# A change to a kernel

A Trainium2 kernel in Tile. Each change is traced through the code before it is run; then its result is given, and at the end why.

## The inputs

The reference program's inputs, by name, type and shape:

~~~text
x: float32 [2, 1024, 256]
cond_2048: float32 [2, 512]
cond_1024: float32 [2, 256]
mask_BxS_ik0: int32 [2, 1024]
mask_BxS_ff1: float32 [2, 1024]
L0_cond_ln_g: float32 [256]
L0_cond_ln_b: float32 [256]
L0_cond_ada_w: float32 [768, 512]
L0_cond_ada_b: float32 [768]
L0_cond_in_proj_w: float32 [1024, 256]
L0_cond_conv_w: float32 [512, 4]
L0_cond_conv_b: float32 [512]
L0_cond_x_proj_w: float32 [96, 512]
L0_cond_dt_proj_w: float32 [512, 64]
L0_cond_dt_proj_b: float32 [512]
L0_cond_A_log: float32 [512, 16]
L0_cond_D_param: float32 [512]
L0_cond_out_proj_w: float32 [256, 512]
L1_cond_norm1_g: float32 [256]
L1_cond_norm1_b: float32 [256]
L1_cond_norm2_g: float32 [256]
L1_cond_norm2_b: float32 [256]
L1_cond_Wx: float32 [512, 256]
L1_cond_bx: float32 [512]
L1_cond_Wz: float32 [512, 256]
L1_cond_bz: float32 [512]
L1_cond_Wf: float32 [256, 512]
L1_cond_bf: float32 [256]
L1_cond_Wada: float32 [768, 512]
L1_cond_bada: float32 [768]
L1_cond_Wc1: float32 [512, 512]
L1_cond_bc1: float32 [512]
L1_cond_Wc2: float32 [512, 512]
L1_cond_bc2: float32 [512]
L1_cond_Wdbc1: float32 [96, 512]
L1_cond_Wdt1: float32 [512, 64]
L1_cond_bdt1: float32 [512]
L1_cond_Alog1: float32 [512, 16]
L1_cond_Dp1: float32 [512]
L1_cond_Wdbc2: float32 [96, 512]
L1_cond_Wdt2: float32 [512, 64]
L1_cond_bdt2: float32 [512]
L1_cond_Alog2: float32 [512, 16]
L1_cond_Dp2: float32 [512]
L2_cond_norm_scale: float32 [256]
L2_cond_norm_bias: float32 [256]
L2_cond_Wq: float32 [256, 256]
L2_cond_bq: float32 [256]
L2_cond_Wk: float32 [256, 256]
L2_cond_bk: float32 [256]
L2_cond_Wv: float32 [256, 256]
L2_cond_bv: float32 [256]
L2_cond_film_emb_W: float32 [512, 512]
L2_cond_film_emb_b: float32 [512]
L2_cond_film_norm_scale: float32 [256]
L2_cond_film_norm_bias: float32 [256]
L2_cond_film_out_W: float32 [256, 256]
L2_cond_film_out_b: float32 [256]
L3_cond_norm_w: float32 [256]
L3_cond_norm_b: float32 [256]
L3_cond_q_w: float32 [256, 256]
L3_cond_q_b: float32 [256]
L3_cond_k_w: float32 [256, 256]
L3_cond_k_b: float32 [256]
L3_cond_v_w: float32 [256, 256]
L3_cond_v_b: float32 [256]
L3_cond_emb_w: float32 [512, 512]
L3_cond_emb_b: float32 [512]
L3_cond_sb_norm_w: float32 [256]
L3_cond_sb_norm_b: float32 [256]
L3_cond_out_w: float32 [256, 256]
L3_cond_out_b: float32 [256]
~~~

## The kernel

This version passes the check below. Parts that the changes do not touch are left out, as marked.

~~~python
from contextlib import ExitStack
import concourse.bass as bass
import concourse.tile as tile
from concourse import mybir
from concourse._compat import with_exitstack
from concourse.bass import ts
from concourse.bass_utils import run_bass_kernel_spmd
from concourse.masks import make_identity
F32 = mybir.dt.float32
I32 = mybir.dt.int32
AF = mybir.ActivationFunctionType
ALU = mybir.AluOpType
AX = mybir.AxisListType
B, T, D, DI, N, R = 2, 1024, 256, 512, 16, 64
H, DH = 16, 16
P = 128
NT = T // P
NS, DS = 4, 32
# ... lines 19 to 24 stand in the diff
    ("ln_g0", 2), ("ln_b0", 2), ("ada_b0", 4), ("conv_w", 16), ("conv_b", 4),
    ("dt_b0", 4), ("D0", 4), ("Alog0", 64),
    ("n2g", 2), ("n2b", 2), ("bx", 4), ("bz", 4), ("bc1", 4), ("bc2", 4),
    ("dt_b1", 4), ("dt_b2", 4), ("D1", 4), ("D2", 4), ("Alog1", 64), ("Alog2", 64),
    ("ng2", 2), ("nb2", 2), ("bk2", 2), ("emb_b2", 4), ("fg2", 2), ("fb2", 2),
    ("ng3", 2), ("nb3", 2), ("bq3", 4), ("bk3", 4), ("emb_b3", 4), ("fg3", 2), ("fb3", 2),
    ("mask3", 16),
):
    _COLS[_name] = (_NCOLS, _n)
    _NCOLS += _n
_ROWS = {n: i for i, n in enumerate(("bf1", "bq2", "bv2", "bo2", "bv3", "bo3"))}
@with_exitstack
def kernel_body(ctx: ExitStack, tc: tile.TileContext, a: dict, out: bass.AP):
    nc = tc.nc
# ... lines 39 to 45 stand in the diff
    home = [act]
    def abuf(shape=(P, T), dtype=F32):
        return home[0].tile(list(shape), dtype, tag="act", name="act_t")
    wides = []
    def wide(tag="wide"):
        bufs = {"dA": 2, "ys": 1, "wide": 3}[tag]
        return wides[-1].tile([P, T], F32, tag=tag, name=f"{tag}_t", bufs=bufs)
    def bank():
        return psC.tile([P, 512], F32, tag="bank", name="bank_t")
    def hb():
# ... lines 56 to 61 stand in the diff
    nc.sync.dma_start(cT, a["condT"])
    mcol_i = const.tile([P, B * NT], I32, tag="mcol_i", name="mcol_i")
    nc.sync.dma_start(mcol_i, a["mask_i_cols"])
    ident = const.tile([P, P], F32, tag="ident", name="ident")
    make_identity(nc, ident)
    ones = const.tile([1, P], F32, tag="ones", name="ones")
    nc.gpsimd.memset(ones, 1.0)
    eps = const.tile([P, 1], F32, tag="eps", name="eps")
    nc.gpsimd.memset(eps, EPS)
    one = const.tile([P, 1], F32, tag="one", name="one")
    nc.gpsimd.memset(one, 1.0)
# ... lines 73 to 86 left out
    fold = const.tile([P, DS], F32, tag="fold", name="fold")
    nc.vector.tensor_reduce(fold, ident.rearrange("p (c n) -> p c n", n=NS), AX.X, ALU.add)
    keep = const.tile([P, B * NT], F32, tag="keep", name="keep")
    nc.vector.tensor_scalar(keep, mcol_i, 1.0, None, ALU.not_equal)
    def col(name, i=0, n=1):
        at, size = _COLS[name]
        assert i + n <= size
        return cols[:, at + i : at + i + n]
    def row(name):
        t = small.tile([1, D], F32, tag="row", name="row", bufs=1)
# ... lines 97 to 99 left out
    for i in range(3):
        t = const.tile([P, 64], F32, tag=f"negA{i}", name=f"negA{i}")
        nc.scalar.activation(t, col(f"Alog{i}", 0, 64), AF.Exp)
        nc.vector.tensor_scalar_mul(t, t, -1.0)
        negA.append(t)
    sc = const.tile([P, 4, B], F32, tag="sc", name="sc")
    nc.scalar.activation(sc, cT, AF.Silu)
    def small_t(shape, tag, bufs=2):
        return small.tile(list(shape), F32, tag=tag, name=tag, bufs=bufs)
    def load_k(name, width):
        tiles = []
        for k in range(4):
            t = abuf((P, width))
            nc.sync.dma_start(t, a[name][ts(k, P), :])
            tiles.append(t)
        return tiles
    def cond_cols(w, bias, n):
        o = const.tile([P, n, B], F32, tag=f"cc_{bias}", name=f"cc_{bias}")
# ... lines 118 to 124 stand in the diff
        nc.vector.tensor_tensor(
            o, ps[:, : n * B].rearrange("p (c b) -> p c b", b=B),
            col(bias, 0, n).unsqueeze(2).to_broadcast([P, n, B]), ALU.add,
        )
        return o
    def cond_rows(w, scb, brow, at, b, name):
# ... lines 131 to 140 stand in the diff
        s = const.tile([P, 2, B], F32, tag=f"{name}s", name=f"{name}s")
        o = const.tile([P, 2, B], F32, tag=f"{name}o", name=f"{name}o")
        for c in range(2):
            nc.vector.tensor_scalar(
                s[:, c, :], mod[:, scale_at + c, :], 1.0, None, ALU.add
            )
            nc.vector.scalar_tensor_tensor(
                o[:, c, :], s[:, c, :], col(bias, c), mod[:, shift_at + c, :], ALU.mult, ALU.add
            )
            nc.vector.tensor_scalar(s[:, c, :], s[:, c, :], col(g, c), None, ALU.mult)
        return s, o
    def spread_cond():
        scb = abuf((P, 4, B, P))
        nc.vector.tensor_copy(scb, sc.unsqueeze(3).to_broadcast([P, 4, B, P]))
        return scb
    cond = {"gate1": [], "s1": [], "o1": []}
# ... lines 157 to 166 stand in the diff
        nc.sync.dma_start(brow, a["ada_row1"])
        w = load_k("ada_w1", 3 * D)
        g1 = abuf((P, 2, D))
        nc.sync.dma_start(g1[:, 0, :], a["norm1_g"].partition_broadcast(P))
        nc.sync.dma_start(g1[:, 1, :], a["norm1_b"].partition_broadcast(P))
        yield
        for b in range(B):
            o = cond_rows(w, scb, brow, 0, b, f"shift1_{b}")
            yield
            s = cond_rows(w, scb, brow, D, b, f"scale1_{b}")
            yield
            cond["gate1"].append(cond_rows(w, scb, brow, 2 * D, b, f"gate1_{b}"))
            t = small_t((P, D), "t")
            nc.gpsimd.tensor_scalar(s, s, 1.0, None, ALU.add)
            nc.gpsimd.tensor_tensor(t, s, g1[:, 1, :], ALU.mult)
            nc.gpsimd.tensor_tensor(o, o, t, ALU.add)
            nc.gpsimd.tensor_tensor(s, s, g1[:, 0, :], ALU.mult)
            cond["s1"].append(s)
            cond["o1"].append(o)
            yield
        for i in (2, 3):
            w = load_k(f"emb_w{i}", 2 * D)
            cond[f"aff{i}"] = affine(
                cond_cols(w, f"emb_b{i}", 4), 0, 2, f"fg{i}", f"fb{i}", f"aff{i}"
            )
            yield
    def weight(name, k, width):
        t = wp.tile([P, k, width], F32, tag=f"w{k * width}", name=f"w_{name}")
        nc.sync.dma_start(t, a[name].rearrange("(k p) m -> p k m", p=P))
        return t
    def weight64(name):
        t = wp.tile([R, DI], F32, tag="dt", name=f"w_{name}")
        nc.sync.dma_start(t, a[name])
        return t
    def positions(src, i):
        return src[ts(i, 512), :].rearrange("(t p) d -> p t d", p=P)
    def pipe(*pairs):
        last = None
        for make, use in pairs:
            if last is not None:
                last[0](last[1])
            last = (use, make())
            yield
        last[0](last[1])
        yield
    def stats(src):
        mv = small_t((P, 4, 2), "mv", 4)
        for j in range(4):
            st = small_t((P, 6), "st", 4)
            nc.vector.bn_stats(st, src[:, j, :])
            nc.vector.bn_aggr(mv[:, j, :], st)
        return mv
    def root(mv):
        r = small_t((P, 4), "rstd", 4)
        nc.scalar.activation(r, mv[:, :, 1], AF.Ln, bias=eps)
        nc.scalar.activation(r, r, AF.Exp, scale=-0.5)
        return r
    def refine(mv, r):
        q = small_t((P, 4), "newt", 4)
        nc.vector.scalar_tensor_tensor(q, mv[:, :, 1], EPS, r, ALU.add, ALU.mult)
        nc.vector.tensor_tensor(q, q, r, ALU.mult)
        nc.vector.tensor_scalar(q, q, -0.5, 1.5, ALU.mult, ALU.add)
        nc.vector.tensor_tensor(r, r, q, ALU.mult)
        nc.vector.scalar_tensor_tensor(q, mv[:, :, 0], -1.0, r, ALU.mult, ALU.mult)
        return q
    def scaled(src, r, q):
        o = abuf((P, 4, D))
        for j in range(4):
            nc.scalar.activation(
                o[:, j, :], src[:, j, :], AF.Identity,
                bias=q[:, j : j + 1], scale=r[:, j : j + 1],
            )
        return o
    def normed(src, res):
        mvs = []
        for t in src:
            mvs.append(stats(t))
            yield
        rs = [root(mv) for mv in mvs]
        yield
        qs = [refine(mv, r) for mv, r in zip(mvs, rs)]
        yield
        for t, r, q in zip(src, rs, qs):
            res.append(scaled(t, r, q))
            yield
    def channels(src, dst, func, scale, bias):
# ... lines 253 to 259 stand in the diff
                dst[c][:, ts(i, 512)], ps, func, bias=bias(c), scale=scale(c)
            )
        return pipe(*(
            (lambda i=i, c=c: turn(i, c), lambda ps, i=i, c=c: take(i, c, ps))
            for i in range(2) for c in range(2)
        ))
    def project(w, wat, src, m, ch):
# ... lines 267 to 304 stand in the diff
    def heads4(w, src):
        pair = [wide() for _ in range(2)]
        for j in range(4):
            r = slice(32 * j, 32 * j + 32)
            nc.tensor.matmul(
                pair[j // 2][:, ts(j % 2, 512)], w(r), src(r), start=True, stop=True
            )
        return pair
    def diag(v, name):
        t = small_t((P, P), name, 1 if name != "dgD" else 2)
        nc.gpsimd.tensor_scalar(t, ident, v, None, ALU.mult)
        return t
    def ssm_inputs(key, u, w_xp, w_dt, dt_b, st):
        dbl = abuf((R + 2 * N, T))
# ... lines 319 to 325 stand in the diff
            return ps
        def take(ch, ps):
            nc.scalar.copy(dbl[:, ts(ch, 512)], ps[: R + 2 * N, :])
        yield from pipe(*(
            (lambda ch=ch: low(ch), lambda ps, ch=ch: take(ch, ps)) for ch in range(2)
        ))
# ... lines 332 to 361 stand in the diff
            nc.sync.dma_start(xt[i], positions(a["x"][b], i))
        w_in = weight("in_w", 2, 2 * DI)
        yield
        o = []
        yield from normed(xt, o)
        xn = [abuf() for _ in range(2)]
        s0, o0 = cond["aff0"]
        yield from channels(
            o, xn, AF.Identity, lambda c: s0[:, c, b : b + 1], lambda c: o0[:, c, b : b + 1]
        )
        w_xp, w_dt = weight("xp_w0", 4, R + 2 * N), weight64("dt_w0")
        u = []
        st["u"] = dbuf((DI, T), f"u0{b}")
# ... lines 375 to 406 stand in the diff
        def one_way(i, st):
            wz = weight(f"c{i}_w", 4, DI)
            w_xp, w_dt = weight(f"xp_w{i}", 4, R + 2 * N), weight64(f"dt_w{i}")
            st["u"] = dbuf((DI, T), f"u{i}{b}")
            z = []
            yield from projected(
                wz, 0, mz, AF.Identity, lambda m: col(f"bc{i}", m), z, True, st["u"]
            )
            yield from ssm_inputs(f"{i}{b}", z, w_xp, w_dt, f"dt_b{i}", st)
        def first():
            xt = [abuf((P, 4, D)) for _ in range(2)]
            for i in range(2):
# ... lines 419 to 425 stand in the diff
                nc.vector.tensor_tensor(v, v, twice(cond["s1"][b], 4), ALU.mult)
                nc.gpsimd.tensor_tensor(v, v, twice(cond["o1"][b], 4), ALU.add)
                yield
            o = []
            yield from normed(skip, o)
            for i, v in enumerate(skip):
                nc.gpsimd.tensor_tensor(v, v, twice(cond["gate1"][b], 4), ALU.mult)
                nc.gpsimd.tensor_tensor(xt[i], xt[i], v, ALU.add)
                nc.sync.dma_start(positions(st1["x"], i), xt[i])
                yield
            xn.extend(abuf() for _ in range(2))
            yield from channels(
                o, xn, AF.Identity, lambda c: col("n2g", c), lambda c: col("n2b", c)
            )
            yield from projected(
                w_xz, DI, xn, AF.Identity, lambda m: col("bz", m), mz
# ... lines 442 to 448 stand in the diff
    def residual(y, w, bias, gate, src, dst):
        def part(v, t2):
            return v[ts(t2, 2 * P), :].rearrange("(t p) d -> p t d", p=P)
        def make(t2):
            xr = small_t((P, 2, D), "xr")
            nc.sync.dma_start(xr, part(src, t2))
            return xr, by_position(w, y, t2, bias)
        def use(t2, v):
            xr, ps = v
            t = small_t((P, 2, D), "t2")
            nc.vector.tensor_tensor(t, ps, twice(gate), ALU.mult)
            nc.gpsimd.tensor_tensor(xr, xr, t, ALU.add)
            nc.sync.dma_start(part(dst, t2), xr)
        return pipe(*(
            (lambda t2=t2: make(t2), lambda v, t2=t2: use(t2, v)) for t2 in range(NT // 2)
        ))
# ... lines 465 to 486 stand in the diff
        def load_bc(self, k):
            for w in range(2):
                t = bcp.tile([P, T], F32, tag="bc", name="bc")
                at = w * N + k * NS
                nc.sync.dma_start(
                    t,
# ... lines 493 to 560 stand in the diff
                nc.vector.tensor_tensor(t, self.ys[d], self.rest[d]["g"], ALU.mult)
                self.res.append(t)
            else:
                if d == 0:
# ... lines 565 to 620 stand in the diff
        for _ in steps:
            pass
    def stylize(b, xb, y, aff, w_o, bias, last):
        s, o = cond[aff]
        hT = [abuf() for _ in range(2)]
        yn = []
        run(normed(y, yn))
        run(channels(
            yn, hT, AF.Silu, lambda c: s[:, c, b : b + 1], lambda c: o[:, c, b : b + 1]
        ))
        for t2 in range(NT // 2):
            ps = by_position(w_o, hT, t2, bias)
            xs = xb[t2 // 2][:, ts(t2 % 2, 2), :]
            nc.vector.tensor_tensor(xs, xs, ps, ALU.add)
# ... lines 635 to 638 left out
    def normed_channels(xb, g, bias):
        xn = [abuf() for _ in range(2)]
        o = []
        run(normed(xb, o))
        run(channels(o, xn, AF.Identity, lambda c: col(g, c), lambda c: col(bias, c)))
        return xn
    def layer2(b, xb, w2):
        xn = normed_channels(xb, "ng2", "nb2")
        mneg_i = abuf((P, T), I32)
        nc.sync.dma_start(mneg_i, a["mask_i"][b].partition_broadcast(P))
        mneg = abuf()
        nc.vector.tensor_scalar(mneg, mneg_i, 1.0, NEG, ALU.is_equal, ALU.mult)
        kp = [abuf((P, 4, D)) for _ in range(2)]
        for c in range(2):
            kT = abuf()
            for ch in range(2):
                nc.vector.scalar_tensor_tensor(
                    kT[:, ts(ch, 512)], project(w2, D, xn, c, ch), col("bk2", c),
                    mneg[:, ts(ch, 512)], ALU.add, ALU.add,
# ... lines 658 to 661 left out
            nc.scalar.activation(kT, kT, AF.Exp, bias=mx, accum_out=sm)
            nc.vector.reciprocal(sm, sm)
            nc.vector.tensor_scalar(kT, kT, sm, None, ALU.mult)
            for i in range(2):
                ps = bank()
                for j in range(4):
                    nc.tensor.transpose(ps[:, ts(j, P)], kT[:, ts(4 * i + j, P)], ident)
                nc.scalar.copy(
# ... lines 670 to 672 left out
        vp = [abuf((P, 4, D)) for _ in range(2)]
        for t2 in range(NT // 2):
            ps = by_position(w2[:, :, 2 * D : 3 * D], xn, t2, r_bv2)
            for i in range(2):
                t = 2 * t2 + i
                nc.vector.tensor_scalar(
                    vp[t // 4][:, t % 4, :], ps[:, i, :],
                    keep[:, b * NT + t : b * NT + t + 1], None, ALU.mult,
                )
        r_bq2 = row("bq2")
        qT = [abuf() for _ in range(2)]
        rq = small.tile([P, NT, H], F32, tag="rq", name="rq")
        for t2 in range(NT // 2):
            ps = by_position(w2[:, :, 0:D], xn, t2, r_bq2)
# ... lines 687 to 691 left out
            nc.vector.tensor_tensor(
                qv, pv, mx.unsqueeze(2).to_broadcast([P, 2 * H, DH]), ALU.subtract
            )
            nc.scalar.activation(q, q, AF.Exp)
            rv = rq[:, ts(t2, 2), :].rearrange("p t h -> p (t h)")
            nc.vector.tensor_reduce(rv, qv, AX.X, ALU.add)
            nc.vector.reciprocal(rv, rv)
            ps = bank()
            for c in range(2):
                for i in range(2):
                    nc.tensor.transpose(ps[:, ts(2 * c + i, P)], q[:, i, ts(c, P)], ident)
            for c in range(2):
                nc.scalar.copy(qT[c][:, ts(t2, 256)], ps[:, ts(c, 256)])
        at = small.tile([P, 2, P], F32, tag="at", name="at")
# ... lines 706 to 730 left out
    def layer3(b, xb, w_qk, w_vo):
        xn = normed_channels(xb, "ng3", "nb3")
# ... lines 733 to 737 left out
        for t2 in range(NT // 2):
# ... lines 739 to 742 left out
            for i in range(2):
                nc.vector.tensor_scalar(
                    v[:, i, :, 0:DH], ps[:, i, :].rearrange("p (h e) -> p h e", e=DH),
                    col("mask3", b * NT + 2 * t2 + i), None, ALU.mult,
                )
            va.append(v)
        ya = []
        for g in range(4):
            qa, ka = abuf(), abuf()
            for ch in range(2):
                nc.scalar.activation(
                    qa[:, ts(ch, 512)], project(w_qk, 0, xn, g, ch), AF.Identity,
                    bias=col("bq3", g),
                )
                ps = bank()
                for k in range(2):
                    nc.tensor.matmul(
                        ps, w_qk[:, k, 512 + g * P : 512 + (g + 1) * P], xn[k][:, ts(ch, 512)],
# ... lines 761 to 763 left out
                nc.scalar.activation(
                    ka[:, ts(ch, 512)], ps, AF.Identity, bias=col("bk3", g)
                )
            mx = abuf((P, NT, P))
# ... lines 768 to 781 left out
            for ch in range(2):
                ps = bank()
                for t in range(4):
                    nc.tensor.transpose(ps[:, ts(t, P)], mx[:, 4 * ch + t, :], ident)
# ... lines 786 to 788 left out
            def scores(step):
                ch, t = divmod(step, NT)
                return heads4(lambda r: ka[r, ts(t, P)], lambda r: qa[r, ts(ch, 512)])
            yg = abuf()
            ahead = scores(0)
            for step in range(2 * NT):
                ch, t = divmod(step, NT)
                if t == 0:
                    av = bank()
                es = [hb() for _ in range(2)]
                for e, ps in zip(es, ahead):
                    nc.scalar.activation(e, ps, AF.Exp)
                if step + 1 < 2 * NT:
                    ahead = scores(step + 1)
                for j in range(4):
                    nc.tensor.matmul(
                        av[32 * j : 32 * j + 32, :],
                        va[t // 2][:, t % 2, 4 * g + j, :], es[j // 2][:, ts(j % 2, 512)],
# ... lines 807 to 810 left out
            ya.append(yg)
        y = [abuf((P, 4, D)) for _ in range(2)]
        for t in range(NT):
            ps = bank()
            for g in range(4):
                nc.tensor.transpose(ps[:, ts(g, P)], ya[g][:, ts(t, P)], ident)
# ... lines 817 to 819 left out
            nc.vector.tensor_tensor(
                y[t // 4][:, t % 4, :].rearrange("p (h e) -> p h e", e=DH),
                pv[:, :, 0:DH], rs.to_broadcast([P, H, DH]), ALU.mult,
            )
        stylize(b, xb, y, "aff3", w_vo[:, :, D:], row("bo3"), True)
    x0 = [dbuf((T, D), f"x0{b}") for b in range(B)]
    x2 = [dbuf((T, D), f"x2{b}") for b in range(B)]
    with ExitStack() as s:
# ... lines 828 to 834 stand in the diff
        s01 = Scan("01", negA[0], "D0", False, True)
        s10 = Scan("10", negA[1], "D1", False, False)
        s20 = Scan("20", negA[2], "D2", True, True, s10)
        s11 = Scan("11", negA[1], "D1", False, False)
        s21 = Scan("21", negA[2], "D2", True, True, s11)
        p00, p01 = layer0(0, s00.st), layer0(1, s01.st)
        p10, p20 = layer1(0, x0[0], s10.st, s20.st)
        p11, p21 = layer1(1, x0[1], s11.st, s21.st)
        later = cond_later()
        def out0(b, y):
            yield from residual(
                y, weight("out_w0", 4, D), None, cond["gate0"][b], a["x"][b], x0[b]
            )
        def out1(b, x1, y):
            yield from residual(
# ... lines 850 to 862 stand in the diff
                lambda: None,
                lambda: behind.add(out1(0, s10.st["x"], s20.res), p21),
                lambda: None,
                lambda: behind.add(out1(1, s11.st["x"], s21.res)),
            ],
        )
        while behind.queue:
            behind.step()
    home[0] = ctx.enter_context(tc.tile_pool(name="act2", bufs=20))
    wides.append(ctx.enter_context(tc.tile_pool(name="psA", bufs=3, space=bass.MemoryType.PSUM)))
    w2 = weight("w2", 2, 4 * D)
    xb = []
    for b in range(B):
        xb.append([abuf((P, 4, D)) for _ in range(2)])
# ... lines 877 to 879 left out
    w_qk = weight("qk_w3", 2, 2 * DI)
    w_vo = weight("vo_w3", 2, 2 * D)
    for b in range(B):
        layer3(b, xb[b], w_qk, w_vo)
def _layout(i):
    import numpy as np
    f = {k: np.asarray(v) for k, v in i.items()}
    def cols(v):
        return v.reshape(-1, P).T
    def cols2(v):
        return v.reshape(-1, P, v.shape[1]).transpose(1, 0, 2).reshape(P, -1)
    def states(v):
        o = v.reshape(DI // DS, DS, NK, NS).transpose(1, 3, 0, 2)
        return o.reshape(P, -1)
    def heads(v, const_at=None):
        o = np.zeros((*v.shape[:-1], H, 32), v.dtype)
        o[..., :DH] = v.reshape(*v.shape[:-1], H, DH)
        if const_at is not None:
            o[..., const_at] = 1.0
        return o.reshape(*v.shape[:-1], H * 32)
    by_name = {
        "ln_g0": cols(f["L0_cond_ln_g"]), "ln_b0": cols(f["L0_cond_ln_b"]),
        "ada_b0": cols(f["L0_cond_ada_b"][: 2 * D]),
        "conv_w": cols2(f["L0_cond_conv_w"]), "conv_b": cols(f["L0_cond_conv_b"]),
# ... lines 904 to 906 left out
        "bx": cols(f["L1_cond_bx"]), "bz": cols(f["L1_cond_bz"]),
# ... lines 908 to 924 left out
    arrays = {
        "x": f["x"],
        "condT": f["cond_2048"].T.reshape(4, P, B).transpose(1, 0, 2),
# ... lines 928 to 932 left out
        "ada_w0": f["L0_cond_ada_w"].T, "ada_row0": f["L0_cond_ada_b"][None, :],
        "ada_w1": f["L1_cond_Wada"].T, "ada_row1": f["L1_cond_bada"][None, :],
        "norm1_g": f["L1_cond_norm1_g"], "norm1_b": f["L1_cond_norm1_b"],
        "emb_w2": f["L2_cond_film_emb_W"], "emb_w3": f["L3_cond_emb_w"],
        "in_w": f["L0_cond_in_proj_w"].T, "xp_w0": f["L0_cond_x_proj_w"].T,
        "dt_w0": f["L0_cond_dt_proj_w"].T, "out_w0": f["L0_cond_out_proj_w"].T,
        "xz_w": np.concatenate([f["L1_cond_Wx"].T, f["L1_cond_Wz"].T], axis=1),
        "c1_w": f["L1_cond_Wc1"].T, "c2_w": f["L1_cond_Wc2"].T,
        "xp_w1": f["L1_cond_Wdbc1"].T, "dt_w1": f["L1_cond_Wdt1"].T,
        "xp_w2": f["L1_cond_Wdbc2"].T, "dt_w2": f["L1_cond_Wdt2"].T,
        "f_w": f["L1_cond_Wf"].T,
# ... lines 944 to 963 left out
~~~

## The check

Each version is built for the chip and then run in the instruction-level simulator with its race detector on. The run must end, and the outputs must be finite and agree with the reference within bounds. A version can fail by a data race, a semaphore race, a deadlock, NaN or inf, wrong values, a read of memory that it has not written, or a refusal by the build. The simulator fills memory that was never written with NaN and refuses most reads of bytes that still belong to an earlier tile. Tile gives a tile its slot at its first write; tiles of one tag take their slots in the order in which the code first writes them, while other ready work may be reordered; a deadlock over slots is found when the kernel is built.

## Change 1, to the kernel above

~~~diff
--- before.py
+++ after.py
@@ -19,6 +19,7 @@
 NK = N // NS
 EPS = 1e-5
 NEG = -1e30
+RATES = (800, 800, 800, 800, 800, 800)
 _COLS = {}
 _NCOLS = 0
 for _name, _n in (
@@ -39,7 +40,7 @@
     const = ctx.enter_context(tc.tile_pool(name="const", bufs=1))
     wp = ctx.enter_context(tc.tile_pool(name="wp", bufs=1))
     act = ctx.enter_context(tc.tile_pool(name="act", bufs=13))
-    hbp = ctx.enter_context(tc.tile_pool(name="hbp", bufs=5))
+    hbp = ctx.enter_context(tc.tile_pool(name="hbp", bufs=6))
     small = ctx.enter_context(tc.tile_pool(name="small", bufs=2))
     dram = ctx.enter_context(tc.tile_pool(name="dram", bufs=1, space=bass.MemoryType.DRAM))
     psC = ctx.enter_context(tc.tile_pool(name="psC", bufs=2, space=bass.MemoryType.PSUM))
@@ -56,6 +57,13 @@
         return hbp.tile([P, T], F32, tag="hb", name="hb_t")
     def dbuf(shape, name):
         return dram.tile(list(shape), F32, tag=name, name=name)
+    work = [0]
+    def mm(o, w, x, **kw):
+        work[0] += x.shape[-1]
+        nc.tensor.matmul(o, w, x, **kw)
+    def flip(o, x):
+        work[0] += P // 2
+        nc.tensor.transpose(o, x, ident)
     cols = const.tile([P, _NCOLS], F32, tag="cols", name="cols")
     nc.sync.dma_start(cols, a["cols"])
     cT = const.tile([P, 4, B], F32, tag="cT", name="cT")
@@ -118,7 +126,7 @@
         ps = bank()
         for c in range(n):
             for k in range(4):
-                nc.tensor.matmul(
+                mm(
                     ps[:, c * B : (c + 1) * B], w[k][:, ts(c, P)], sc[:, k, :],
                     start=(k == 0), stop=(k == 3),
                 )
@@ -131,10 +139,8 @@
         o = const.tile([P, D], F32, tag=name, name=name)
         ps = bank()
         for k in range(4):
-            nc.tensor.matmul(
-                ps[:, :D], scb[:, k, b, :], w[k][:, at : at + D], start=(k == 0), stop=False
-            )
-        nc.tensor.matmul(ps[:, :D], ones, brow[:, at : at + D], start=False, stop=True)
+            mm(ps[:, :D], scb[:, k, b, :], w[k][:, at : at + D], start=(k == 0), stop=False)
+        mm(ps[:, :D], ones, brow[:, at : at + D], start=False, stop=True)
         nc.scalar.copy(o, ps[:, :D])
         return o
     def affine(mod, scale_at, shift_at, g, bias, name):
@@ -157,10 +163,16 @@
     def cond_first():
         w = load_k("ada_w0", 3 * D)
         cond["aff0"] = affine(cond_cols(w, "ada_b0", 4), 2, 0, "ln_g0", "ln_b0", "aff0")
-        scb = spread_cond()
-        brow = abuf((1, 3 * D))
-        nc.sync.dma_start(brow, a["ada_row0"])
-        cond["gate0"] = [cond_rows(w, scb, brow, 2 * D, b, f"gate0_{b}") for b in range(B)]
+        def gates():
+            scb = spread_cond()
+            brow = abuf((1, 3 * D))
+            nc.sync.dma_start(brow, a["ada_row0"])
+            yield
+            cond["gate0"] = []
+            for b in range(B):
+                cond["gate0"].append(cond_rows(w, scb, brow, 2 * D, b, f"gate0_{b}"))
+                yield
+        return gates()
     def cond_later():
         scb = spread_cond()
         brow = abuf((1, 3 * D))
@@ -253,7 +265,7 @@
         def turn(i, c):
             ps = bank()
             for j in range(4):
-                nc.tensor.transpose(ps[:, ts(j, P)], src[i][:, j, ts(c, P)], ident)
+                flip(ps[:, ts(j, P)], src[i][:, j, ts(c, P)])
             return ps
         def take(i, c, ps):
             nc.scalar.activation(
@@ -267,38 +279,53 @@
         ps = bank()
         n = len(src)
         for k in range(n):
-            nc.tensor.matmul(
+            mm(
                 ps, w[:, k, wat + m * P : wat + (m + 1) * P], src[k][:, ts(ch, 512)],
                 start=(k == 0), stop=(k == n - 1),
             )
         return ps
-    def projected(w, wat, src, func, bias, res, keep=True, to=None):
+    def silu(t):
+        nc.scalar.activation(t, t, AF.Silu)
+        nc.scalar.preload_act_table_set("natural_log_exp_and_others")
+    def projected(w, wat, src, func, bias, res, keep=True, to=None, count=None):
         def take(m, ch, ps):
             if ch == 0:
                 res.append(abuf())
             kw = {} if bias is None else {"bias": bias(m)}
-            nc.scalar.activation(res[-1][:, ts(ch, 512)], ps, func, **kw)
-            if ch == 1:
-                if to is not None:
-                    nc.sync.dma_start(to[ts(m, P), :], res[-1])
-                if not keep:
-                    res.pop()
-        return pipe(*(
-            (lambda m=m, ch=ch: project(w, wat, src, m, ch),
-             lambda ps, m=m, ch=ch: take(m, ch, ps))
-            for m in range(4) for ch in range(2)
-        ))
+            nc.scalar.activation(res[-1][:, ts(ch, 512)], ps, AF.Identity, **kw)
+        def leave(m):
+            if func is AF.Silu:
+                silu(res[-1])
+            if to is not None:
+                nc.sync.dma_start(to[ts(m, P), :], res[-1])
+            if not keep:
+                res.pop()
+            if count is not None:
+                count.append(m)
+        ps = project(w, wat, src, 0, 0)
+        yield
+        for m in range(4):
+            take(m, 0, ps)
+            ps = project(w, wat, src, m, 1)
+            yield
+            take(m, 1, ps)
+            if m < 3:
+                ps = project(w, wat, src, m + 1, 0)
+            if func is AF.Silu:
+                yield
+            leave(m)
+            yield
     def by_position(w, src, t2, bias=None):
         ps = bank().rearrange("p (t d) -> p t d", t=2)
         n = len(src)
         for i in range(2):
             for k in range(n):
-                nc.tensor.matmul(
+                mm(
                     ps[:, i, :], src[k][:, ts(2 * t2 + i, P)], w[:, k, :],
                     start=(k == 0), stop=(bias is None and k == n - 1),
                 )
             if bias is not None:
-                nc.tensor.matmul(ps[:, i, :], ones, bias, start=False, stop=True)
+                mm(ps[:, i, :], ones, bias, start=False, stop=True)
         return ps
     def twice(v, n=2):
         return v.unsqueeze(1).to_broadcast([P, n, D])
@@ -319,7 +346,7 @@
         def low(ch):
             ps = bank()
             for k in range(4):
-                nc.tensor.matmul(
+                mm(
                     ps[: R + 2 * N, :], w_xp[:, k, :], u[k][:, ts(ch, 512)],
                     start=(k == 0), stop=(k == 3),
                 )
@@ -332,30 +359,32 @@
         st["bc"] = dbuf((2 * N, T), f"bc_{key}")
         nc.sync.dma_start(st["bc"], dbl[R : R + 2 * N, :])
         st["dt"] = dbuf((2, DI, T), f"dt_{key}")
-        made = []
         def high(d, ch):
             ps = bank()
-            nc.tensor.matmul(
-                ps, w_dt[:, ts(d, P)], dbl[:R, ts(ch, 512)], start=True, stop=True
-            )
+            mm(ps, w_dt[:, ts(d, P)], dbl[:R, ts(ch, 512)], start=True, stop=True)
             return ps
-        def parts(d, ch, ps):
-            if ch == 0:
-                made.append((abuf(), abuf()))
-            dt, dtu = made[-1]
+        def parts(d, ch, ps, dt, dtu):
             nc.scalar.activation(dt[:, ts(ch, 512)], ps, AF.Abs, bias=col(dt_b, d))
             nc.scalar.activation(dtu[:, ts(ch, 512)], ps, AF.Relu, bias=col(dt_b, d))
-            if ch == 1:
-                nc.scalar.activation(dt, dt, AF.Exp, scale=-1.0)
-                nc.scalar.activation(dt, dt, AF.Ln, bias=one)
-                nc.gpsimd.tensor_tensor(dt, dt, dtu, ALU.add)
-                nc.sync.dma_start(st["dt"][0, ts(d, P), :], dt)
-                nc.gpsimd.tensor_tensor(dtu, dt, u[d], ALU.mult)
-                nc.sync.dma_start(st["dt"][1, ts(d, P), :], dtu)
-        yield from pipe(*(
-            (lambda d=d, ch=ch: high(d, ch), lambda ps, d=d, ch=ch: parts(d, ch, ps))
-            for d in range(4) for ch in range(2)
-        ))
+        ps = high(0, 0)
+        yield
+        for d in range(4):
+            dt, dtu = abuf(), abuf()
+            parts(d, 0, ps, dt, dtu)
+            ps = high(d, 1)
+            yield
+            parts(d, 1, ps, dt, dtu)
+            yield
+            nc.scalar.activation(dt, dt, AF.Exp, scale=-1.0)
+            nc.scalar.activation(dt, dt, AF.Ln, bias=one)
+            if d < 3:
+                ps = high(d + 1, 0)
+            yield
+            nc.gpsimd.tensor_tensor(dt, dt, dtu, ALU.add)
+            nc.sync.dma_start(st["dt"][0, ts(d, P), :], dt)
+            nc.gpsimd.tensor_tensor(dtu, dt, u[d], ALU.mult)
+            nc.sync.dma_start(st["dt"][1, ts(d, P), :], dtu)
+            st["have"].append(d)
     def layer0(b, st):
         xt = [abuf((P, 4, D)) for _ in range(2)]
         for i in range(2):
@@ -375,32 +404,31 @@
         st["g"] = dbuf((DI, T), f"g0{b}")
         for m in range(4):
             dg = [diag(col("conv_w", 4 * m + j), f"dg{j}") for j in range(4)]
-            xin = abuf()
-            def take(ch, ps):
-                nc.scalar.copy(xin[:, ts(ch, 512)], ps)
-            yield from pipe(*(
-                (lambda ch=ch: project(w_in, 0, xn, m, ch), lambda ps, ch=ch: take(ch, ps))
-                for ch in range(2)
-            ))
+            xin, t = abuf(), abuf()
             def conv(ch):
                 ps = bank()
                 for j in range(4):
                     lag = j if ch == 0 else 0
-                    nc.tensor.matmul(
+                    mm(
                         ps[:, lag:], dg[3 - j], xin[:, 512 * ch + lag - j : 512 * ch + 512 - j],
                         start=(j == 0), stop=(j == 3),
                     )
                 return ps
-            t = abuf()
-            def silu(ch, ps):
-                nc.scalar.activation(t[:, ts(ch, 512)], ps, AF.Silu, bias=col("conv_b", m))
-            yield from pipe(*(
-                (lambda ch=ch: conv(ch), lambda ps, ch=ch: silu(ch, ps)) for ch in range(2)
-            ))
+            def shifted(ch, ps):
+                nc.scalar.activation(t[:, ts(ch, 512)], ps, AF.Identity, bias=col("conv_b", m))
+            yield from pipe(
+                (lambda: project(w_in, 0, xn, m, 0), lambda ps: nc.scalar.copy(xin[:, :512], ps)),
+                (lambda: project(w_in, 0, xn, m, 1), lambda ps: nc.scalar.copy(xin[:, 512:], ps)),
+                (lambda: conv(0), lambda ps: shifted(0, ps)),
+                (lambda: conv(1), lambda ps: shifted(1, ps)),
+            )
+            silu(t)
             nc.sync.dma_start(st["u"][ts(m, P), :], t)
             u.append(t)
-        yield from projected(w_in, DI, xn, AF.Silu, None, [], False, st["g"])
         yield from ssm_inputs(f"0{b}", u, w_xp, w_dt, "dt_b0", st)
+        yield from projected(
+            w_in, DI, xn, AF.Silu, None, [], False, st["g"], st["gates"]
+        )
     def layer1(b, x0, st1, st2):
         mz = []
         xn = []
@@ -419,7 +447,7 @@
                 nc.sync.dma_start(xt[i], positions(x0, i))
             w_xz = weight("xz_w", 2, 2 * DI)
             st1["x"] = dbuf((T, D), f"x1{b}")
-            yield
+            yield 2 * T
             skip = []
             yield from normed(xt, skip)
             for v in skip:
@@ -442,7 +470,7 @@
             )
             st2["g"] = dbuf((DI, T), f"g1{b}")
             yield from projected(
-                w_xz, 0, xn, AF.Silu, lambda m: col("bx", m), [], False, st2["g"]
+                w_xz, 0, xn, AF.Silu, lambda m: col("bx", m), [], False, st2["g"], st2["gates"]
             )
             yield from one_way(1, st1)
         return first(), one_way(2, st2)
@@ -465,22 +493,30 @@
     class Behind:
         def __init__(self):
             self.queue = []
+            self.credit = 0
         def add(self, *steps):
             self.queue.extend(steps)
         def step(self):
             while self.queue:
+                at = work[0]
                 try:
-                    next(self.queue[0])
-                    return
+                    least = next(self.queue[0])
+                    return max(work[0] - at, least or 256)
                 except StopIteration:
                     self.queue.pop(0)
-        def finish(self, steps):
-            while any(steps is q for q in self.queue):
+            return 0
+        def slot(self, columns):
+            self.credit = min(self.credit + columns, 2 * T)
+            while self.queue and self.credit > 0:
+                self.credit -= self.step()
+        def until(self, done):
+            while not done():
+                assert self.queue
                 self.step()
     behind = Behind()
     class Scan:
         def __init__(self, key, nA, Dp, rev, gate, add=None):
-            self.st = {"key": key}
+            self.st = {"key": key, "have": [], "gates": []}
             self.nA, self.Dp, self.rev, self.gate, self.add = nA, Dp, rev, gate, add
             self.bc = [[None] * NK, [None] * NK]
             self.sp, self.ys, self.rest, self.res = {}, {}, {}, []
@@ -493,68 +529,71 @@
                     self.st["bc"][at : at + NS, :].unsqueeze(0).to_broadcast([DS, NS, T]),
                 )
                 self.bc[w][k] = t
-        def load_spread(self, c):
-            self.sp[c] = []
-            for w in range(2):
-                t = spread.tile([P, T], F32, tag=f"sp{w}", name=f"sp{w}")
-                nc.sync.dma_start(
-                    t,
-                    self.st["dt"][w, c * DS : (c + 1) * DS, :]
-                    .unsqueeze(1).to_broadcast([DS, NS, T]),
-                )
-                self.sp[c].append(t)
+        def load_spread(self, c, w):
+            behind.until(lambda: len(self.st["have"]) > c // 4)
+            t = spread.tile([P, T], F32, tag=f"sp{w}", name=f"sp{w}")
+            nc.sync.dma_start(
+                t,
+                self.st["dt"][w, c * DS : (c + 1) * DS, :]
+                .unsqueeze(1).to_broadcast([DS, NS, T]),
+            )
+            self.sp[c, w] = t
         def load_rest(self, d):
             srcs = {"u": self.st["u"]}
             if self.add is not None:
                 srcs["y"] = self.add.st["y"]
-            if self.gate:
-                srcs["g"] = self.st["g"]
             self.rest[d] = {"D": diag(col(self.Dp, d), "dgD")}
             for key, src in srcs.items():
-                t = fin.tile(
-                    [P, T], F32, tag=f"f{key}", name=f"f{key}", bufs=2 if key == "g" else 1
-                )
+                t = fin.tile([P, T], F32, tag=f"f{key}", name=f"f{key}")
                 nc.sync.dma_start(t, src[ts(d, P), :])
                 self.rest[d][key] = t
+        def load_gate(self, d):
+            if self.gate:
+                behind.until(lambda: len(self.st["gates"]) > d)
+                t = fin.tile([P, T], F32, tag="fg", name="fg")
+                nc.sync.dma_start(t, self.st["g"][ts(d, P), :])
+                self.rest[d]["g"] = t
         def decay(self, c, k):
             dA = wide("dA")
             at = c * NK + k
-            nc.scalar.activation(dA, self.sp[c][0], AF.Exp, scale=self.nA[:, at : at + 1])
+            nc.scalar.activation(dA, self.sp[c, 0], AF.Exp, scale=self.nA[:, at : at + 1])
             return dA
         def inputs(self, c, k):
             e = hb()
-            nc.gpsimd.tensor_tensor(e, self.sp[c][1], self.bc[0][k], ALU.mult)
+            nc.gpsimd.tensor_tensor(e, self.sp[c, 1], self.bc[0][k], ALU.mult)
             return e
         def tile(self, c, k, dA, e):
-            h = e if k == NK - 1 else dA
+            far = k % 2 == 1 and c % 2 == 0
+            h = e if far else dA
             if self.rev:
                 nc.vector.tensor_tensor_scan(
                     h[:, ::-1], dA[:, ::-1], e[:, ::-1], 0.0, ALU.mult, ALU.add
                 )
             else:
                 nc.vector.tensor_tensor_scan(h, dA, e, 0.0, ALU.mult, ALU.add)
-            eng = nc.gpsimd if k == NK - 1 else nc.vector
+            eng = nc.gpsimd if far else nc.vector
             eng.tensor_tensor(e, h, self.bc[1][k], ALU.mult)
-        def fold(self, c, k, e):
-            d, at = divmod(c, 4)
-            if at == 0 and k == 0:
-                self.ys[d] = wide("ys")
-                rest = self.rest[d]
-                for ch in range(2):
-                    nc.tensor.matmul(
-                        self.ys[d][:, ts(ch, 512)], rest["D"], rest["u"][:, ts(ch, 512)],
-                        start=True, stop=False,
-                    )
-                    if self.add is not None:
-                        nc.tensor.matmul(
-                            self.ys[d][:, ts(ch, 512)], ident, rest["y"][:, ts(ch, 512)],
-                            start=False, stop=False,
-                        )
+        def begin(self, d):
+            self.ys[d] = wide("ys")
+            rest = self.rest[d]
             for ch in range(2):
                 nc.tensor.matmul(
-                    self.ys[d][at * DS : (at + 1) * DS, ts(ch, 512)], fold,
-                    e[:, ts(ch, 512)], start=False, stop=(k == NK - 1),
-                )
+                    self.ys[d][:, ts(ch, 512)], rest["D"], rest["u"][:, ts(ch, 512)],
+                    start=True, stop=False,
+                )
+                if self.add is not None:
+                    nc.tensor.matmul(
+                        self.ys[d][:, ts(ch, 512)], ident, rest["y"][:, ts(ch, 512)],
+                        start=False, stop=False,
+                    )
+        def fold(self, d, cp, k, es):
+            for ch in range(2):
+                for j, e in enumerate(es):
+                    at = (2 * cp + j) * DS
+                    nc.tensor.matmul(
+                        self.ys[d][at : at + DS, ts(ch, 512)], fold, e[:, ts(ch, 512)],
+                        start=False, stop=(k == NK - 1),
+                    )
         def finish(self, d):
             t = yp.tile([P, T], F32, tag="y", name="y")
             if self.gate:
@@ -565,56 +604,79 @@
                     self.st["y"] = dbuf((DI, T), f"y_{self.st['key']}")
                 nc.scalar.copy(t, self.ys[d])
                 nc.sync.dma_start(self.st["y"][ts(d, P), :], t)
-    def chain(scans, ready, rates, after):
-        tiles = [(i, c, k) for i in range(len(scans)) for c in range(DI // DS) for k in range(NK)]
-        dA, e = {}, {}
-        owed = 0.0
-        loaded = set()
-        def load(i, c):
-            if i < len(scans) and c <= last_c and (i, c) not in loaded:
-                loaded.add((i, c))
-                scans[i].load_spread(c)
-        def ahead(n, made, kind):
-            if n < len(tiles) and n not in made:
-                i, c, k = tiles[n]
-                made[n] = getattr(scans[i], kind)(c, k)
-        last_c = DI // DS - 1
-        behind.finish(ready[0])
-        for k in range(NK):
-            scans[0].load_bc(k)
-        load(0, 0)
-        scans[0].load_rest(0)
-        for n, (i, c, k) in enumerate(tiles):
+    def chain(scans, rates, after):
+        pairs = [
+            (i, d, cp, k)
+            for i in range(len(scans)) for d in range(4) for cp in range(2) for k in range(NK)
+        ]
+        made = {"decay": {}, "inputs": {}}
+        def ahead(n, kind):
+            if n < 2 * len(pairs):
+                i, d, cp, k = pairs[n // 2]
+                made[kind][n] = getattr(scans[i], kind)(4 * d + 2 * cp + n % 2, k)
+        def fold(p):
+            i, d, cp, k = pairs[p]
+            if cp == 0 and k == 0:
+                scans[i].begin(d)
+            scans[i].fold(d, cp, k, [made["inputs"].pop(2 * p + j) for j in range(2)])
+        def following(p):
+            q = p - pairs[p][3] + NK
+            if q < len(pairs):
+                i, d, cp, _ = pairs[q]
+                return scans[i], 4 * d + 2 * cp
+        s = scans[0]
+        behind.until(lambda: s.st["have"])
+        for w in range(2):
+            s.load_spread(0, w)
+        s.load_bc(0)
+        for w in range(2):
+            s.load_spread(1, w)
+        for k in range(1, NK):
+            s.load_bc(k)
+        s.load_rest(0)
+        ahead(0, "decay")
+        ahead(0, "inputs")
+        ahead(1, "inputs")
+        for p, (i, d, cp, k) in enumerate(pairs):
             s = scans[i]
-            if k == 0:
-                if c == last_c - 1 and i + 1 < len(scans):
-                    behind.finish(ready[i + 1])
-                    scans[i + 1].load_rest(0)
-                elif c % 4 == 2 and c < last_c - 1:
-                    s.load_rest(c // 4 + 1)
-                if c == last_c and i + 1 < len(scans):
-                    scans[i + 1].load_bc(0)
-                    load(i + 1, 0)
-                else:
-                    load(i, c + 1)
-            for m in range(n, n + 2):
-                ahead(m, dA, "decay")
-            for m in range(n, n + 3):
-                ahead(m, e, "inputs")
-            owed += rates[i]
-            while owed >= 1.0:
-                behind.step()
-                owed -= 1.0
-            if k == 1 and c % 4 == 0:
-                if c:
-                    s.finish(c // 4 - 1)
-                elif i:
-                    scans[i - 1].finish(3)
+            nxt = following(p)
+            final = d == 3 and cp == 1
+            if k == 0 and nxt:
+                for w in range(2):
+                    nxt[0].load_spread(nxt[1], w)
+            if k == 1 and cp == 1:
+                if d < 3:
+                    s.load_rest(d + 1)
+                elif nxt:
+                    nxt[0].load_rest(0)
+            ahead(2 * p + 2, "inputs")
+            if k == 2 and nxt:
+                nxt[0].load_spread(nxt[1] + 1, 1)
+            ahead(2 * p + 1, "decay")
+            if p:
+                fold(p - 1)
+            first = cp == 0 and k == 0
+            ended = first and p and ((i, d - 1) if d else (i - 1, 3))
+            if ended and not scans[ended[0]].gate:
+                scans[ended[0]].finish(ended[1])
+            behind.slot(rates[i])
+            s.tile(4 * d + 2 * cp, k, made["decay"].pop(2 * p), made["inputs"][2 * p])
+            if ended:
+                if scans[ended[0]].gate:
+                    scans[ended[0]].finish(ended[1])
+                if d == 0:
                     after[i - 1]()
-            s.tile(c, k, dA.pop(n), e[n])
-            s.fold(c, k, e.pop(n))
-            if c == last_c and k < NK - 1 and i + 1 < len(scans):
-                scans[i + 1].load_bc(k + 1)
+            if first:
+                s.load_gate(d)
+            ahead(2 * p + 2, "decay")
+            if k == 2 and nxt:
+                nxt[0].load_spread(nxt[1] + 1, 0)
+            ahead(2 * p + 3, "inputs")
+            behind.slot(rates[i])
+            s.tile(4 * d + 2 * cp + 1, k, made["decay"].pop(2 * p + 1), made["inputs"][2 * p + 1])
+            if final and i + 1 < len(scans):
+                scans[i + 1].load_bc(k)
+        fold(len(pairs) - 1)
         scans[-1].finish(3)
         after[-1]()
     def run(steps):
@@ -828,7 +890,7 @@
         s.enter_context(tc.manual_schedule())
         bcp, spread, fin, yp = [
             s.enter_context(tc.tile_pool(name=n, bufs=k))
-            for n, k in (("bcp", 10), ("spread", 2), ("fin", 1), ("yp", 4))
+            for n, k in (("bcp", 8), ("spread", 3), ("fin", 1), ("yp", 4))
         ]
         wides.append(s.enter_context(tc.tile_pool(name="psS", bufs=1, space=bass.MemoryType.PSUM)))
         s00 = Scan("00", negA[0], "D0", False, True)
@@ -850,13 +912,12 @@
                 y, weight("f_w", 4, D), row("bf1"), cond["gate1"][b], x1, x2[b]
             )
         behind.add(p00)
-        behind.step()
-        cond_first()
-        behind.add(p01, later)
+        for _ in range(7):
+            behind.step()
+        behind.add(cond_first(), p01, later)
         chain(
             [s00, s01, s10, s20, s11, s21],
-            [p00, later, p10, p20, p11, p21],
-            [1.1, 1.2, 1.2, 1.2, 1.2, 1.0],
+            RATES,
             [
                 lambda: behind.add(out0(0, s00.res), p10),
                 lambda: behind.add(out0(1, s01.res), p20, p11),
~~~

### Trace

1. Hunks in order.
- `RATES` is six times 800. `hbp` goes from 5 to 6 slots of [P, T] F32.
- `mm` and `flip` count columns into `work[0]`.
- `cond_first` runs its first part at once and returns generator `gates()`, which keeps four `abuf` tiles `w`.
- `projected` and the second half of `ssm_inputs` are unrolled with yields and append to `gates` and `have`.
- layer0 moves its gate projection behind `ssm_inputs`.
- `Behind` gets `credit`, `slot`, `until`; `finish(steps)` goes.
- `Scan`: one spread tile per call, separate `load_gate`, `fg` down to one buffer, `far` tiles, `begin`, `fold` over pairs.
- `chain` walks pairs. `bcp` 10→8, `spread` 2→3, `yp` stays 4. The `ready` list goes.

2. Space: `hbp` grows 4 KiB, `spread` two tags by 4 KiB each, `bcp` shrinks 8 KiB, `fg` shrinks 4 KiB. The net is 0, so no sum is needed.

3. `hb`, 6 slots. At pair p, `ahead(2 * p + 2, "inputs")` precedes `fold(p - 1)`, so e(2p-2) to e(2p+2) are live: five. After the fold, `ahead(2 * p + 3, ...)` makes four. The same holds at p = 0 (three, then four) and at the last pair. Closed by six slots.

4. `dA`, 2 slots of two banks, plus `ys` two banks and `psC` two: eight banks. decay(2p+1) is second; decay(2p+2) follows `s.tile(... pop(2 * p) ...)`, the last reader of the first. No excess.

5. `spread`, 3 slots per tag. At k = 0 c+2 is loaded as the third. At k = 2 sp1 of c+3 follows `ahead(2 * p + 2, "inputs")`, which is inputs(c, 3), the last reader of sp[c,1]; sp0 of c+3 follows decay(c, 3). At the next k = 0, c+4 takes c+1's slots, whose last readers inputs(c+1, 3) and decay(c+1, 3) stand at k = 2 and k = 3. Holds.

6. `bcp`, 8 slots, exactly one scan's set. `scans[i + 1].load_bc(k)` comes after both tiles of the final pair's k, so bc[0][k] and bc[1][k] have no later reader. The next scan's inputs at the final k = 3 need bc[0][0], loaded at k = 0. Fine.

7. Operands of `far` (k odd, c even): the scan reads dA in PSUM and e in SBUF and writes e; then `nc.gpsimd` multiplies e by bc, both in SBUF. The Trainium skill's PSUM page bars GpSimd from PSUM; the `far` choice of `h = e` keeps it out. Legal.

8. `fu`, `fy`, `fg`. `load_rest(d+1)` at cp 1, k 1 follows `begin(d)`, issued in the second iteration of d. `load_gate(d)` follows `finish(d-1)`. `s20.load_rest(0)` reads `s10.st["y"]` rows of d = 0, written by `finish(0)`. In order.

9. `act`, 13 slots. While p00 runs with `w` (4) held: xn 2, u 4, dbl 1, then dt and dtu make 13. The previous d's dt and dtu have their last readers before the next two `abuf()`. It just fits.

10. `yp`, 4 slots of tag y. `finish` of gated scans does `t = yp.tile(...)` and `self.res.append(t)`. s00 fills all four; their readers are `out0(0, s00.res)`, where every t2 reads all four. The fifth is `s01.finish(0)`, at scan 1, d = 1, first pair. Question: has out0(0) been issued by then? Before the change, `behind.finish(ready[1])` with `later` emptied p01 and `later` ahead of scan 1. That force is gone; now only `slot` pacing and `until` for have and gates remain. `until` waits for neither `later` nor out0.

11. The queue after start is p00's rest, gates, p01, later; `after[0]` appends out0(0) and p10 at scan 1's first pair. Credit: 64 slots in scan 0, 16 in scan 1 d = 0, one more before the finish: 81 slots, 64800 columns. Charges by `max(work[0] - at, least or 256)`:
- Slot 1 goes to p00's dt work; then `load_gate(0)` forces p00, uncharged, through gates[0]. That leaves about 64000.
- p00's rest, m = 1, 2, 3 of `projected`: 2304 + 2304 + 1536 = 6144.
- gates: 256 + 1280 + 1280 = 2816. Sum 8960.
- p01: load 256, normed 6 × 256 = 1536, channels 5 × 256 = 1280. Each m of the conv loop: 1024 + 1024 + 2042 + 2048 + 256 = 6394, four times 25576. low: 2048 + 2048 + 256 = 4352. high and parts: 512 + 3 × 1280 + 1024 = 5376. Gate projection: 1024 + 3 × 2304 + 1536 = 9472. Sum 47848, running total 56808.
- later: 256, two times 3 × 1280, two times 256: 8448, running total 65256.
- out0(0): four makes of 2 × 4 × 256 = 2048, to 73448, about slot 93.

12. Could a forced `until` give enough free progress? s01's first `load_spread` comes after 56 slots, about 44000 credited; `have` needs the step beginning near 43752, so nearly nothing is forced. s01's `load_gate(0)` comes after slot 65, about 51200 against 50664: nothing forced. So when `s01.finish(0)` is issued, `later` is not even at its end and none of out0(0)'s matmuls is in the code order. The shortfall is over 9000 columns, so a few misjudged steps do not change it.

13. Consequence: the block runs under `tc.manual_schedule()`, so engines get the code order. VectorE's multiply in `finish(0)` waits for a y slot, which is free only after out0(0)'s matmuls. Those stand on TensorE behind `begin(1)`, which writes the single `ys` buffer and must wait for that same multiply to read it. The skill's TensorE page has MATMULs run in program order, so they cannot overtake. VectorE waits for TensorE and TensorE for VectorE: a cycle.

14. Remaining places. The queue is never empty where `until` asserts: p10 is added at scan 1, p20 and p11 at scan 2, p21 at scan 4. `psC` holds one bank across a yield and in `chain` only the queue's head uses it. The order p00, gates, out0 gives `cond["gate0"]` in time. `cond["aff0"]` is set after seven steps, before `channels` reads it in the eighth.

15. Weighing: slots for hb, dA, spread, bc and act all close. The y slots do not: four held tiles, a fifth requested about twelve slots before their readers are issued. This is fixed by column counts and met when the kernel is built. The remaining doubt is whether `manual_schedule` might still move out0's matmuls forward. Forecast: a slot deadlock on tag y between `s01.finish(0)` and out0(0).

Verdict before the run: it deadlocks (chance of passing: 12 in 100).

### Result

The version deadlocked.

~~~text
DeadlockException: Deadlock detected!
Tile fg_1802 (needed by I-1803, InstDMACopy from kernel.py::554) is waiting for a slot of tag 'fg' (without tag= or offset=, a tile's tag is its name) of pool 'fin' (bufs=1); all of that tag's slots are held by fg_1546.
Tile y_1800 (needed by I-1801, InstTensorTensor from kernel.py::600) is waiting for a slot of tag 'y' (without tag= or offset=, a tile's tag is its name) of pool 'yp' (bufs=4); all of that tag's slots are held by y_1065, y_1279, y_1544, y_844.
Tile dA_t_1847 (needed by I-1848, InstActivation from kernel.py::559) is waiting for a slot of tag 'dA' of pool 'psS' (bufs=2); all of that tag's slots are held by dA_t_1779, dA_t_1804.
If the tiles on a line above must be live at the same time, raise bufs= for their tag or give some of them another tag.
  line 1021, in kernel: with tile.TileContext(nc) as tc:
~~~

## Trying a fix

Steps 10 to 13 found it: y_1800 is `s01.finish(0)`'s tile, and y_844, y_1065, y_1279 and y_1544 are `s00.res`. fg_1802 and dA_t_1847 stall behind it. `chain` must issue `out0` or `out1` before a later scan's `finish`, hence before its next `begin`.

~~~diff
--- before.py
+++ after.py
@@ -658,4 +658,6 @@
             first = cp == 0 and k == 0
             ended = first and p and ((i, d - 1) if d else (i - 1, 3))
+            if ended:
+                behind.until(lambda: not any(q.res for q in scans[: ended[0]]))
             if ended and not scans[ended[0]].gate:
                 scans[ended[0]].finish(ended[1])
@@ -908,8 +910,10 @@
                 y, weight("out_w0", 4, D), None, cond["gate0"][b], a["x"][b], x0[b]
             )
+            y.clear()
         def out1(b, x1, y):
             yield from residual(
                 y, weight("f_w", 4, D), row("bf1"), cond["gate1"][b], x1, x2[b]
             )
+            y.clear()
         behind.add(p00)
         for _ in range(7):
~~~

Each residual empties its list only after its last step, so `until` puts every reader of the four held y tiles before the fifth y write, for s01, s10 and s11 alike. Each residual is already queued one d earlier, so the assertion on the queue holds. Pool sizes and queue order stay. The risk is a later fault that this deadlock hid, likely in layer 1's part of the chain. Chance of passing: 80 in 100.

The patched version passed the check.

The run confirms that this deadlock is gone and no other fails the check; the patched version was not run on a chip. The patch cures the fault, although `until` also issues the residual's last stores and runs one step of the next generator. It gives up paced credit there, since any unissued residual work, and whatever is still queued ahead of it, comes in one uncharged burst. The guards for s10 and s11 were not tested alone.

## Why change 1 failed

The message names the slots; that engines keep code order here is read from `tc.manual_schedule()` and fits the message. A slot is freed once its tile's readers have run, so a reader issued after the write that waits for its slot, behind work that waits for that write, never runs. Before the change the drain by `ready[1]` ended p01 and `later` ahead of scan 1, so the first residual headed the queue, ahead of p10.

On a chip. The build stops while the instructions are being ordered, so no program exists and nothing reaches a chip.

The trace in hindsight. The forecast was right, and by the true cause. Steps 10 to 13 decided it: the fifth `y` tile, the lost forced drain, the column count and the cycle through `begin(1)`. Recounted, 6144, 2816, 47848, 8448 and 73448 hold, as do 81 slots and about slot 93.

Step 3 has one slip: "The same holds at p = 0 (three, then four) and at the last pair." At the last pair `if n < 2 * len(pairs)` stops both `ahead` calls, so four tiles are live, then two after the fold; its closing stands.

Step 15's "about twelve slots before their readers are issued" is nearer ten for the last reader. `slot` starts a step while any credit is left, so the fourth make begins at about slot 91, and slot 93 is where it is paid for. The first make comes at about slot 83, still behind `begin(1)`.

The result settles the doubt in step 15. The patched version passes with the pool sizes and `RATES` unchanged, in line with the closings of steps 3, 5, 6 and 9.

To carry over. When a change moves the work that reads held tiles, for instance by replacing a forced drain with paced credit, check for each tag whether those readers are issued before the write that needs their slot, or at least not behind work that waits for that write.
